# Second-half FFN weights: the hi/lo split of w13 is kept in DRAM and reloaded, and low-rank products open some accumulation groups

A Trainium2 kernel in raw Bass, reviewed for correctness before it was run.

## The reference

~~~python
import numpy as np
import jax
import jax.numpy as jnp
def _softmax(x, axis=-1):
    return jax.nn.softmax(x, axis=axis)
def _gelu(x):
    return jax.nn.gelu(x, approximate=True)
def _silu(x):
    return jax.nn.silu(x)
def _sigmoid(x):
    return jax.nn.sigmoid(x)
def _layernorm(x, axis=-1, eps=1e-05):
    m = jnp.mean(x, axis=axis, keepdims=True)
    v = jnp.var(x, axis=axis, keepdims=True)
    return (x - m) / jnp.sqrt(v + eps)
def _scatter_add(tgt, idx, src, axis=0):
    return tgt.at[idx].add(src)
def _segment_sum(src, seg, n):
    return jax.ops.segment_sum(src, seg, n)
kernel_name = 'mk_seq_postln_d1_jaxref_r4_c45933'
def setup_inputs(seed: int=0):
    np.random.seed(seed)
    _w = jnp.asarray
    def _L0_attn_setup():
        import jax, jax.numpy as jnp
        import numpy as np
        K_FACTOR = 0.5
        key = jax.random.key(seed)
        k1, k2, k3, k4 = jax.random.split(key, 4)
        B, S, H, I = (1, 512, 1024, 2752)
        x = jax.random.normal(k1, (B, S, H), dtype=jnp.float32)
        w_gate = jax.random.normal(k2, (I, H), dtype=jnp.float32) * 0.02
        w_up = jax.random.normal(k3, (I, H), dtype=jnp.float32) * 0.02
        w_down = jax.random.normal(k4, (H, I), dtype=jnp.float32) * 0.02
        return {'x': x, 'w_gate': w_gate, 'w_up': w_up, 'w_down': w_down}
    _L0_attn_in = _L0_attn_setup()
    def _L0_ffn_setup():
        import jax, jax.numpy as jnp
        import numpy as np
        LORA_SCALING = 1.0 / 2.0
        def _qlora_linear(x, wq, A, B):
            w = jnp.tile(wq, (1, 4))
            base = x @ w.T
            lora = x @ A.T @ B.T
            return base + lora * LORA_SCALING
        key = jax.random.key(seed)
        ks = jax.random.split(key, 10)
        d, h, r = (1024, 2752, 2)
        return {'x': jax.random.normal(ks[0], (16, 1, d), dtype=jnp.float32), 'w1q': jax.random.normal(ks[1], (h, d // 4), dtype=jnp.float32) * 0.02, 'a1': jax.random.normal(ks[2], (r, d), dtype=jnp.float32) * 0.02, 'b1': jax.random.normal(ks[3], (h, r), dtype=jnp.float32) * 0.02, 'w3q': jax.random.normal(ks[4], (h, d // 4), dtype=jnp.float32) * 0.02, 'a3': jax.random.normal(ks[5], (r, d), dtype=jnp.float32) * 0.02, 'b3': jax.random.normal(ks[6], (h, r), dtype=jnp.float32) * 0.02, 'w2q': jax.random.normal(ks[7], (d, h // 4), dtype=jnp.float32) * 0.02, 'a2': jax.random.normal(ks[8], (r, h), dtype=jnp.float32) * 0.02, 'b2': jax.random.normal(ks[9], (d, r), dtype=jnp.float32) * 0.02}
    _L0_ffn_in = _L0_ffn_setup()
    _d = {'L0_attn_x': _L0_attn_in['x'], 'L0_attn_w_gate': _L0_attn_in['w_gate'], 'L0_attn_w_up': _L0_attn_in['w_up'], 'L0_attn_w_down': _L0_attn_in['w_down'], 'L0_ffn_w1q': _L0_ffn_in['w1q'], 'L0_ffn_a1': _L0_ffn_in['a1'], 'L0_ffn_b1': _L0_ffn_in['b1'], 'L0_ffn_w3q': _L0_ffn_in['w3q'], 'L0_ffn_a3': _L0_ffn_in['a3'], 'L0_ffn_b3': _L0_ffn_in['b3'], 'L0_ffn_w2q': _L0_ffn_in['w2q'], 'L0_ffn_a2': _L0_ffn_in['a2'], 'L0_ffn_b2': _L0_ffn_in['b2']}
    _x0 = _d['L0_attn_x']
    _d['L0_attn_x'] = jax.random.normal(jax.random.fold_in(jax.random.key(seed), 1), (2, 1024, 1024), dtype=_x0.dtype)
    del _x0
    return _d
def reference(L0_attn_x, L0_attn_w_gate, L0_attn_w_up, L0_attn_w_down, L0_ffn_w1q, L0_ffn_a1, L0_ffn_b1, L0_ffn_w3q, L0_ffn_a3, L0_ffn_b3, L0_ffn_w2q, L0_ffn_a2, L0_ffn_b2):
    def _L0_attn_ref(x, w_gate, w_up, w_down):
        import jax, jax.numpy as jnp
        import numpy as np
        K_FACTOR = 0.5
        s = jax.nn.silu(jnp.einsum('bsh,ih->bsi', x, w_gate))
        B, S, I = s.shape
        k = int(K_FACTOR * I)
        _, idx = jax.lax.top_k(-jnp.abs(s), k)
        flat = s.reshape(B * S, I)
        rows = jnp.arange(B * S)[:, None]
        flat = flat.at[rows, idx.reshape(B * S, k)].set(0.0)
        s = flat.reshape(B, S, I)
        s = s * jnp.einsum('bsh,ih->bsi', x, w_up)
        return jnp.einsum('bsi,hi->bsh', s, w_down)
    def _L0_ffn_ref(x, w1q, a1, b1, w3q, a3, b3, w2q, a2, b2):
        import jax, jax.numpy as jnp
        import numpy as np
        LORA_SCALING = 1.0 / 2.0
        def _qlora_linear(x, wq, A, B):
            w = jnp.tile(wq, (1, 4))
            base = x @ w.T
            lora = x @ A.T @ B.T
            return base + lora * LORA_SCALING
        gate = jax.nn.silu(_qlora_linear(x, w1q, a1, b1))
        up = _qlora_linear(x, w3q, a3, b3)
        return _qlora_linear(gate * up, w2q, a2, b2)
    x = L0_attn_x
    x = _layernorm(x + _L0_attn_ref(x, L0_attn_w_gate, L0_attn_w_up, L0_attn_w_down), axis=-1)
    x = _layernorm(x + _L0_ffn_ref(x, L0_ffn_w1q, L0_ffn_a1, L0_ffn_b1, L0_ffn_w3q, L0_ffn_a3, L0_ffn_b3, L0_ffn_w2q, L0_ffn_a2, L0_ffn_b2), axis=-1)
    return x
_drawn_inputs = setup_inputs
def setup_inputs(seed=0):
    import zlib
    import numpy as np
    out = dict(_drawn_inputs(seed))
    spreads = {}
    factors = {'L0_ffn_a1': 8.0,
     'L0_ffn_b1': 8.0,
     'L0_ffn_a3': 8.0,
     'L0_ffn_b3': 8.0,
     'L0_ffn_a2': 8.0,
     'L0_ffn_b2': 8.0}
    for name, (base, spread) in spreads.items():
        noise = np.random.default_rng([zlib.crc32(name.encode()), seed]).standard_normal(out[name].shape)
        drawn = base * np.exp(spread * noise) if base else spread * noise
        out[name] = jnp.asarray(drawn.astype(out[name].dtype))
    for name, factor in factors.items():
        out[name] = (out[name] * factor).astype(out[name].dtype)
    return out
~~~

## The kernel before

This version passed the check below.

Parts that the change does not touch are left out, as marked.

~~~python
from contextlib import ExitStack
import concourse.bass as bass
from concourse import mybir
F32 = mybir.dt.float32
F32R = mybir.dt.float32r
I8 = mybir.dt.int8
I32 = mybir.dt.int32
ALU = mybir.AluOpType
ACT = mybir.ActivationFunctionType
AX = mybir.AxisListType
P = 128
TOK, H, I = 2048, 1024, 2752
TB = 512
NB = TOK // TB
NT = TB // P
KH = H // P
CW = 512
WIDTHS = (CW, CW, CW, CW, 384, 320)
NJ = len(WIDTHS)
FIRST = [sum(WIDTHS[:j]) for j in range(NJ)]
assert sum(WIDTHS) == I
EW = 344
KEEP_FROM = I // 2
NC = -(-I // P)
TAIL = I - (NC - 1) * P
SQ = 32
GROUPS = P // SQ
RING = 5
SETS = [list(range(FIRST[j] // P, -(-(FIRST[j] + WIDTHS[j]) // P))) for j in range(NJ)]
ROUNDS = 6
BIG = 1.0e30
EPS = 1e-5
NG = NJ * KH
ND = 2 * NC
Y_ROWS = NT * H // TB
YC = NC - Y_ROWS
J_Y = next(j for j in range(NJ) if SETS[j][-1] >= YC)
J_ORDER = list(range(J_Y, NJ)) + list(range(J_Y - 1, -1, -1))
D_ORDER = [c for j in J_ORDER for c in SETS[j][::-1]]
Y_USED = 2 * (NC - SETS[J_Y][0])
assert TAIL == P // 2 and sorted(D_ORDER) == list(range(NC))
J_LAST = [J_Y - 1] + [j for j in J_ORDER if j != J_Y - 1]
D_LAST = [c for j in J_LAST for c in SETS[j][::-1]]
Y_USED_LAST = Y_USED + 2 * len(SETS[J_Y - 1])
XF_BANKS = ((4, 6, 5), (2, 3, 7), (5, 6, 7))
FOLDED = [(0, 0), (0, 1), (1, 0), (1, 1), (0, 2), (1, 2), (2, 0), (2, 1), (2, 2)]
Q4 = 4
HQ = H // Q4
KQ = HQ // P
IQ = I // Q4
CQ = -(-IQ // P)
LASTQ = IQ - (CQ - 1) * P
PAIR = 2 * LASTQ
R = 2
LORA = 0.5
STEPS = (CQ - 1) * Q4 + Q4 // 2
IB = (CQ - 1) * Q4 * P + Q4 // 2 * PAIR
T2 = PAIR
LR = T2 + R
assert T2 % 32 == 0 and LR <= P
NW2 = 2 * CQ
UP = 32
QUAD = (0, UP, 2 * UP, 3 * UP)
LX = QUAD[-1] + 3 * R
PAIRS = STEPS // 2
FOLDS = 2 * CQ
SENT_0 = (16, 20, 24, 32, 36, 43)
CAST_0 = (21, 25, 29, 37, 41, 47)
A_AT, A_LAST = (8, 11, 12, 13), (6, 8, 10, 12)
TOKENS_AT, TOKENS_LAST = (14, 15, 21, 24), (13, 14, 24, 28)
STORE_AT, STORE_LAST = (19, 22, 30, 31), (22, 25, 30, 35)
def sent_at(b, n):
    first = SENT_0 if b == 0 else [KH * (j + 2) - 1 for j in range(NJ)]
    at = [(j, n - f) for j, f in enumerate(first)]
    twos = {2: (0, 1), 3: (2, 3)}
    ones = {2: (0,), 3: (1,), 4: (2,), 5: (3,)}
    return [(j, k, (twos if b == 0 or j == NJ - 1 else ones).get(k, ())) for j, k in at if 0 <= k < GROUPS + 2]
def cast_at(b, n):
    first = CAST_0 if b == 0 else [KH * (j + 2) + (6 if j < NJ - 1 else 4) for j in range(NJ)]
    return [(j, n - f) for j, f in enumerate(first) if f <= n < f + NT]
def width(j):
    return WIDTHS[j]
# ... lines 83 to 90 left out
LAST_D = down_at(NB - 1)
USED2 = LAST_D + ND
def rows_of(c):
    return P if c < CQ - 1 else PAIR
def rows2_of(c):
    return P if c < CQ - 1 else LR
def steps_of(c):
    return Q4 if c < CQ - 1 else Q4 // 2
def number(h, p, bb):
    return 2 * PAIRS * h + 2 * p + bb
def ends(p):
    return p % 2 == 1 or p == PAIRS - 1
def place(m):
    c = m // Q4
    return c, m - Q4 * c, rows_of(c)
class Steps:
    def __init__(self, eng, sem):
# ... lines 108 to 112 left out
    def done(self):
        self.eng.wait_ge(self.sem, self.base + self.n)
    def done_apart(self, passed):
        self.done()
        self.eng.sem_inc(passed, 1)
    def loop(self, i, per):
        self.outer.append((self.base, self.n))
        self.base, self.n = self.base + self.n + i * per, 0
    def end(self, per, count):
        assert self.n == per, (self.n, per)
        base, n = self.outer.pop()
        self.base, self.n = base, n + per * count
def program(nc, xT, xtok, wg, wu, wd, w13, w2, a13, arow, a2, b1, b3, out):
    x1 = nc.dram_tensor("x1", (NB, P, NT, H), F32, kind="Internal").ap()
    folded = nc.dram_tensor("folded", (3, P, NT * HQ), F32, kind="Internal").ap()
    turning = nc.dram_tensor("turning", (NB, NJ, P, NT * CW), F32, kind="Internal").ap()
    with ExitStack() as ctx:
        def sem(name):
            return ctx.enter_context(nc.semaphore(name))
        room = 212600
        arena = ctx.enter_context(nc.sbuf_tensor("arena", [P, room], I8))
        start = nc.sbuf_base - room if nc.sbuf_base >= room else 0
        at = {"next": start}
        def sb(name, shape, dt, size, offset=None):
            n = size
            for d in shape[1:]:
                n *= d
            o = at["next"] if offset is None else offset
            if offset is None:
                at["next"] = -(-(o + n) // 32) * 32
                assert at["next"] <= start + room, (name, at["next"] - start)
# ... lines 144 to 227 left out
        hq1l = put("hq1l", [P, CQ, TB], F32R)
        w13h = put("w13h", [P, 2, 2, 512], F32R)
        assert over["at"] <= at["sgn"]
        hqh, hql = (hq0h, hq1h), (hq0l, hq1l)
        fold = (sb("fold0", [P, CQ, TB], F32, 4, offset=at["hq0l"]), sb("fold1", [P, CQ, TB], F32, 4, offset=at["hq1l"]))
        w13_in_place = sb("w13_in_place", [P, 2, 2, 512], F32, 4, offset=at["w13l"])
        ya = (sb("ya0", [P, 2, H], F32, 4, offset=at["w13l"]), sb("ya1", [P, 2, H], F32, 4, offset=at["w13h"]))
        over["at"] = at["sgn"]
        x1T = put("x1T", [P, 2, KH, P], F32)
        xf = put("xf", [P, KQ, P], F32)
        rep2 = put("rep2", [P, NT, P], F32)
        assert over["at"] <= at["ident"]
# ... lines 240 to 256 left out
        psum = ctx.enter_context(nc.psum_tensor("banks", [P, 8, 512], F32))
        banks = [psum[:, i, :] for i in range(8)]
        raw_in = [sem(f"raw_in{i}") for i in range(RING)]
        w13_in = [[sem(f"w13_in{i}{w}") for w in range(2)] for i in range(2)]
        x_raw = [sem(f"x_raw{i}") for i in range(KH)]
        x_hi, x_lo = sem("x_hi"), sem("x_lo")
# ... lines 263 to 265 left out
        g_done, g_freed = sem("g_done"), sem("g_freed")
        u0_copied, w0_ready = sem("u0_copied"), sem("w0_ready")
        u_done, u_freed = sem("u_done"), sem("u_freed")
        squares_done, t_hi, t_lo = sem("squares_done"), sem("t_hi"), sem("t_lo")
        t_out = sem("t_out")
        t_in = [sem(f"t_in{i}") for i in range(2)]
        d_done, d_evac = sem("d_done"), sem("d_evac")
        probe, signs = sem("probe"), sem("signs")
        flag_ready = sem("flag_ready")
        x_in, ve_ready, rstd_ready, nb_ready, norm_done, x1_out = (
            sem("x_in"), sem("ve_ready"), sem("rstd_ready"), sem("nb_ready"), sem("norm_done"), sem("x1_out"))
        xa_in = [sem(f"xa_in{i}") for i in range(2)]
        small_in, b_zero, b_in, b_ready, sel_ready = (
            sem("small_in"), sem("b_zero"), sem("b_in"), sem("b_ready"), sem("sel_ready"))
        l_fold = sem("l_fold")
        w13_hi, w13_lo, w13_used = sem("w13_hi"), sem("w13_lo"), sem("w13_used")
        x1t_done, x1t_ready, t1_done, l_ready = sem("x1t_done"), sem("x1t_ready"), sem("t1_done"), sem("l_ready")
        gg_done, uu_done, s_done, h_done, f_done = (
            sem("gg_done"), sem("uu_done"), sem("s_done"), sem("h_done"), sem("f_done"))
        xs_ready = sem("xs_ready")
        a_in, tok_done, xf_out, xf_in = sem("a_in"), sem("tok_done"), sem("xf_out"), sem("xf_in")
        xt_in = [sem(f"xt_in{i}") for i in range(2)]
        rep_ready, xf_turned, xs0_hi, xs0_ready = sem("rep_ready"), sem("xf_turned"), sem("xs0_hi"), sem("xs0_ready")
        acc_ready, t2_done, t2_ready = sem("acc_ready"), sem("t2_done"), sem("t2_ready")
        qh_done, ql_done, e_done, e_evac, out_done = (
            sem("qh_done"), sem("ql_done"), sem("e_done"), sem("e_evac"), sem("out_done"))
        y_in = [sem(f"y_in{i}") for i in range(2)]
        passed_dve, passed_pool, passed_pe, passed_sp = (
            sem("passed_dve"), sem("passed_pool"), sem("passed_pe"), sem("passed_sp"))
        exact_s = sem("exact_s")
        consts, dve_s, act_s, pool_s = sem("consts"), sem("dve_s"), sem("act_s"), sem("pool_s")
        block = ctx.enter_context(nc.Block())
        FRONT, BACK = slice(0, NT - 1), slice(NT - 1, NT)
        def ring(n, cols=CW):
            return slice(n % RING * CW, n % RING * CW + cols)
        J_A = next(j for j in range(NJ) if FIRST[j] + width(j) > I - H)
        def in_chunk(j, t):
            o = NT * FIRST[j] + t * width(j)
            return slice(o, o + width(j))
        def cols(j):
            return slice(FIRST[j], FIRST[j] + width(j))
        def h_part(h, j, g):
            n = len(SETS[j]) * P
# ... lines 309 to 315 left out
        def _(sp):
            def load(n, src, cols):
                if n >= RING:
                    sp.wait_ge(pe_used, n - RING + 1)
                sp.sem_inc(passed_sp, 1)
                sp.dma_start(w_in_place[:, ring(n, cols)], src).then_inc(raw_in[n % RING], 16)
            def load_gu(w, base, i):
                load(base + i, w[i, :, 0:width(i // KH)], width(i // KH))
            def load_x(b, k):
                if b:
                    sp.wait_ge(pe_used, gate_at(b) - KH + k + 1)
                sp.sem_inc(passed_sp, 1)
                sp.dma_start(x_in_place[:, k, :], xT[b, :, k * TB:(k + 1) * TB]).then_inc(x_raw[k], 16)
            def send_squares(b, n):
                for j, k, back in sent_at(b, n):
                    o, m = SETS[j][0] * TB, len(SETS[j]) * P
                    bounce = turning[b, j, :, 0:GROUPS * m]
                    if k == 0:
                        sp.wait_ge(squares_done, NT * (NJ * b + j + 1))
                        sp.sem_inc(passed_sp, 1)
                        sp.dma_start(bounce, squares[:, o:o + GROUPS * m]).then_inc(t_out, 16)
                    if back:
# ... lines 338 to 391 left out
            def x_tiles(b):
                sp.wait_ge(pe_used, down_at(b) + (Y_USED if b < NB - 1 else Y_USED_LAST))
                sp.sem_inc(passed_sp, 1)
                sp.dma_start(y[:, :, :], xtok[b, :, :, :]).then_inc(x_in, 16)
            load_gate(0)
# ... lines 397 to 417 left out
            def load_xa(b, t):
                sp.wait_ge(x1_out, 16 * NT * (b + 1))
                sp.sem_inc(passed_sp, 1)
                if t < 2:
                    sp.wait_ge(xf_turned, (6, 9)[t])
                else:
                    sp.wait_ge(x1t_done, t - 1)
                sp.sem_inc(passed_sp, 1)
                sp.dma_start(xa[:, (t + 1) % 2, :], x1[b, :, t, :]).then_inc(xa_in[t % 2], 16)
            def load_xf(b):
                sp.wait_ge(xf_out, 16 * NT * (b + 1))
                sp.sem_inc(passed_sp, 1)
                if b == 2:
                    sp.wait_ge(xf_turned, 2)
                    sp.sem_inc(passed_sp, 1)
                sp.dma_start(xa[:, b % 2, :], folded[b, :, :]).then_inc(xf_in, 16)
            def load_13(h, p):
                n = PAIRS * h + p
                if n >= 2:
                    sp.wait_ge(w13_used, n - 1)
                else:
                    sp.wait_ge(pe_used, LAST_D + Y_USED_LAST)
                if h and p < 2:
                    sp.sem_inc(passed_sp, 1)
                    sp.wait_ge(out_done, 16 * NT * (2 * h - 1))
                for w in range(2):
                    sp.sem_inc(passed_sp, 1)
                    sp.dma_start(w13_in_place[:, n % 2, w, :], w13[p, w, :, :]).then_inc(w13_in[n % 2][w], 16)
            def load_y(b):
                if b % 2 == 0:
                    sp.wait_ge(w13_used, PAIRS * (b // 2 + 1))
                    sp.sem_inc(passed_sp, 1)
                    for i in range(2):
                        sp.dma_start(ya[i][:, :, :], x1[b, :, 2 * i:2 * i + 2, :]).then_inc(y_in[0], 16)
                else:
                    if b == 1:
                        sp.wait_ge(x1_out, 16 * NT * NB)
                    else:
                        sp.wait_ge(out_done, 16 * NT * (b - 1))
                    sp.sem_inc(passed_sp, 1)
                    sp.dma_start(y[:, :, :], x1[b, :, :, :]).then_inc(y_in[1], 16)
            for d in range(ND):
                load_d(NB - 1, d)
                send_squares(NB - 1, NG + d)
                tokens_at(NB, d, A_LAST, STORE_LAST, TOKENS_LAST)
                if d == 5:
                    sp.wait_ge(pe_used, LAST_D)
                if 5 <= d < 5 + 2 * NW2 and d % 2:
                    load_w2((d - 5) // 2)
                if 12 <= d < 18:
                    load_b((d - 12) // 2, d % 2)
                if d == 18:
                    load_small()
                if d in (33, 35):
                    load_xf((d - 33) // 2)
                if d == 34:
                    x_tiles(NB - 1)
            for p in range(2):
                load_13(0, p)
            for h in range(2):
                for p in range(2, PAIRS):
                    load_13(h, p)
                    if h == 0 and p == PAIRS - 2:
                        load_xf(2)
                    if h and p == PAIRS - 2:
                        load_y(3)
                load_y(2 * h)
                if h == 0:
                    load_xa(3, 0)
                    load_y(1)
                    for t in range(1, NT):
                        load_xa(3, t)
                    for p in range(2):
                        load_13(1, p)
            sp.wait_ge(out_done, 16 * NT * NB)
        @block.gpsimd
        def _(pool):
            nc.gpsimd.memset(ident[:], 0.0).then_inc(pool_s, 1)
            pool.wait_ge(pool_s, 1)
            nc.gpsimd.affine_select(out=ident[:], in_=ident[:], compare_op=ALU.not_equal, fill=1.0, base=0,
                                    pattern=[[-1, P]], channel_multiplier=1).then_inc(consts, 1)
            nc.gpsimd.iota(iota8[:], pattern=[[1, 8]], base=0, channel_multiplier=0,
                           allow_small_or_imprecise_dtypes=True).then_inc(consts, 1)
            nc.gpsimd.memset(mhalf[:], -0.5).then_inc(pool_s, 1)
            pool.wait_ge(pool_s, 2)
# ... lines 503 to 526 left out
            def low_gate(b):
                for i in range(NG):
# ... lines 529 to 531 left out
                    if b == 1 and KH <= i < KH + NT:
                        gate_times_up(NJ - 1, i - KH)
            def inv_std(n, whole=slice(0, NT)):
                pool.wait_ge(ve_ready, n + 1)
                nc.gpsimd.tensor_tensor(rstd[:, whole], ve[:, whole], mhalf[:, whole], ALU.pow).then_inc(rstd_ready, 1)
# ... lines 537 to 550 left out
            for d in range(ND):
                low_d(NB - 1, d)
                if d >= ND - NW2:
                    e = d - (ND - NW2)
                    c, sl, rows = e // 2, slice((e % 2) * 512, (e % 2 + 1) * 512), rows2_of(e // 2)
                    pool.wait_ge(w2_hi, e + 1)
                    less(w2h[0:rows, c, sl], w2l[0:rows, c, sl], w2_in_place[0:rows, c, sl], w2_lo)
            def low_13(h, p):
                n = PAIRS * h + p
                for w in range(2):
                    pool.wait_ge(w13_hi, 2 * n + w + 1)
                    less(w13h[:, n % 2, w, :], w13l[:, n % 2, w, :], w13_in_place[:, n % 2, w, :], w13_lo)
            def low_q(h, c, bb):
                rows = rows_of(c)
                pool.wait_ge(qh_done, FOLDS * h + 2 * c + bb + 1)
                nc.gpsimd.tensor_tensor(hql[bb][0:rows, c, :], fold[bb][0:rows, c, :], hqh[bb][0:rows, c, :].bitcast(F32),
                                        ALU.subtract).then_inc(ql_done, 1)
            def pairs(h):
                for p in range(PAIRS):
                    if p < PAIRS - 1:
                        low_13(h, p + 1)
                    if p and ends(p - 1):
                        low_q(h, (p - 1) // 2, 1)
                    if ends(p):
                        low_q(h, p // 2, 0)
                low_q(h, CQ - 1, 1)
            low_13(0, 0)
            pairs(0)
            inv_std(NB - 1)
            inv_std(NB)
            low_13(1, 0)
            inv_std(NB + 1)
            pairs(1)
            inv_std(NB + 2)
            inv_std(2 * NB - 1, FRONT)
            inv_std(2 * NB, BACK)
        @block.scalar
        def _(act):
            st = Steps(act, act_s)
            def high(landed, count, hi, piece):
                act.wait_ge(landed, count)
                nc.scalar.copy(hi, piece).then_inc(hi_done, 1)
            def high_ring(n, cols):
                high(raw_in[n % RING], 16 * (n // RING + 1), wh[:, ring(n, cols)], w_in_place[:, ring(n, cols)])
            def high_gu(base, i):
                high_ring(base + i, width(i // KH))
# ... lines 597 to 601 left out
            def evac(b, j):
                if b >= 2 and j == J_A:
                    act.wait_ge(tok_done, NT * (b - 1))
                for t in range(NT):
# ... lines 606 to 611 left out
                    dst = s0[:, in_chunk(j, t)] if b == 0 else v[:, t, cols(j)]
                    nc.scalar.activation(dst, banks[2 * t + j % 2][:, 0:width(j)], ACT.Silu).then_inc(g_freed, 1)
            def gate(b):
                for j in range(NJ):
# ... lines 616 to 668 left out
            def copy_u(j):
                for t in range(NT):
                    if t < NT - 1:
                        act.wait_ge(u_done, 3 * j + t + 1)
                    else:
                        act.wait_ge(pe_used, up_at(0) + KH * (j + 1))
                    nc.scalar.copy(w0[:, in_chunk(j, t)], banks[2 * t + j % 2][:, 0:width(j)]).then_inc(u0_copied, 1)
            def up_0(i):
                high_gu(up_at(0), i)
# ... lines 678 to 717 left out
            for d in range(ND):
                high_d(NB - 1, d)
                turned(NB - 1, NG + d)
                if d == 32:
                    act.wait_ge(tok_done, 3 * NT)
                    act.wait_ge(b_in, 16 * 12)
                    nc.scalar.mul(b13[0:LX, :], braw[0:LX, :], LORA).then_inc(b_ready, 1)
                if d >= ND - NW2 - 2 and d < ND - 2:
                    e = d - (ND - NW2 - 2)
                    c, sl, rows = e // 2, slice((e % 2) * 512, (e % 2 + 1) * 512), rows2_of(e // 2)
                    act.wait_ge(w2_raw[e], 16)
                    nc.scalar.copy(w2h[0:rows, c, sl], w2_in_place[0:rows, c, sl]).then_inc(w2_hi, 1)
            def high_13(h, p):
                n = PAIRS * h + p
                for w in range(2):
                    act.wait_ge(w13_in[n % 2][w], 16 * (n // 2 + 1))
                    if n == 0 and w == 0:
                        act.wait_ge(pe_used, USED2)
                    nc.scalar.copy(w13h[:, n % 2, w, :], w13_in_place[:, n % 2, w, :]).then_inc(w13_hi, 1)
            def high_xf(b, k):
                act.wait_ge(xf_turned, FOLDED.index((b, k)) + 1)
                nc.scalar.copy(xsh[:, b % 2, k, :], banks[XF_BANKS[b][k]]).then_inc(xs0_hi, 1)
            def turned_x(i):
                act.wait_ge(x1t_done, i + 1)
                if i >= 2:
                    act.wait_ge(t1_done, i - 1)
                    act.wait_ge(l_fold, i - 1)
                for n in range(2):
                    nc.scalar.copy(x1T[:, i % 2, 4 * n:4 * n + 4, :].rearrange("p k t -> p (k t)"), banks[5 + n])\
                        .then_inc(x1t_ready, 1)
            def high_q(h, c, bb):
                rows = rows_of(c)
                act.wait_ge(f_done, FOLDS * h + 2 * c + bb + 1)
                nc.scalar.copy(hqh[bb][0:rows, c, :], fold[bb][0:rows, c, :]).then_inc(qh_done, 1)
            def pairs(h):
                for p in range(PAIRS):
                    if p < PAIRS - 1:
                        high_13(h, p + 1)
                    rows = rows_of(p // 2)
                    for bb in range(2):
                        s = number(h, p, bb)
                        if p == bb == 0:
                            if h == 0:
                                act.wait_ge(b_ready, 2)
                            else:
                                act.wait_ge(l_fold, NT)
                        act.wait_ge(gg_done, 2 * (s + 1))
                        if s:
                            act.wait_ge(h_done, s)
                        nc.scalar.activation(sg[0:rows, :, :], psum[0:rows, 4 * (s % 2):4 * (s % 2) + 2, :], ACT.Silu)\
                            .then_inc(s_done, 1)
                        if bb == 1 and ends(p):
                            high_q(h, p // 2, 0)
# ... lines 771 to 777 left out
            def second(b):
                if b == 0:
                    for k in range(KQ):
                        high_xf(2, k)
                    act.wait_ge(nb_ready, NB)
                    for t in range(NT):
                        norm_x1(NB - 1, t)
                for t in range(NT):
                    if b == 1:
                        turned_x(t)
                    if b % 2 and t < 2:
                        if t == 0:
                            act.wait_ge(nb_ready, NB + b)
                        norm_out(b - 1, 2 * t)
                        norm_out(b - 1, 2 * t + 1)
                if b == 1:
                    high_13(1, 0)
            high_13(0, 0)
            for b in range(2):
                for k in range(KQ):
                    high_xf(b, k)
            pairs(0)
            second(0)
            second(1)
            pairs(1)
            second(2)
            second(3)
            for n, tiles in ((2 * NB - 1, range(NT - 1)), (2 * NB, (NT - 1,))):
                act.wait_ge(nb_ready, n + 1)
                for t in tiles:
                    norm_out(NB - 1, t)
        @block.vector
        def _(dve):
            st = Steps(dve, dve_s)
            es = Steps(dve, exact_s)
            EXACT = 2 + 31 * (5 + NT) + NT + 1 + NT * (1 + 7 * (I // EW))
            V = nc.vector
# ... lines 815 to 865 left out
            def search(b):
# ... lines 867 to 895 left out
                Q = I // 2
# ... lines 897 to 983 left out
            def take_down(b1, n):
                dve.wait_ge(x_in, 16 * (b1 + 1))
                for t in range(NT):
# ... lines 987 to 990 left out
                    s = y[:, t, n * 512:(n + 1) * 512]
                    V.tensor_tensor(s, banks[2 * t + n][:, :], s, ALU.add).then_inc(d_evac, 1)
                dve.wait_ge(d_evac, 8 * b1 + 4 * (n + 1))
            def norm_sums(n, tile, tiles=range(NT), whole=slice(0, NT)):
                for t in tiles:
                    for i in range(2):
# ... lines 997 to 999 left out
                if tiles[-1] == whole.stop - 1:
# ... lines 1001 to 1004 left out
                    V.tensor_scalar(ve[:, whole], mv[:, whole, 1], EPS, None, ALU.add).then_inc(ve_ready, 1)
            def norm_bias(n, whole=slice(0, NT)):
                dve.wait_ge(rstd_ready, n + 1)
                V.scalar_tensor_tensor(out=nbias[:, whole], in0=mv[:, whole, 0], scalar=-1.0, in1=rstd[:, whole], op0=ALU.mult,
# ... lines 1009 to 1017 left out
            def take_up(b):
                masked(b, 0)
                for j in range(NJ):
                    for t in range(NT):
# ... lines 1022 to 1025 left out
                        else:
                            dve.wait_ge(pe_used, up_at(b) + KH * (j + 1))
                        V.tensor_tensor(s, banks[2 * t + j % 2][:, 0:width(j)], s, ALU.mult).then_inc(u_freed, 1)
                    turn(b, j)
                    if j < NJ - 1:
# ... lines 1031 to 1138 left out
            def fold_x(b, t):
                i = t
                dve.wait_ge(x1t_ready, 2 * (i + 1))
                if t == 0:
                    dve.wait_ge(uu_done, 4 * PAIRS)
                if i:
                    dve.wait_ge(xs_ready, i)
# ... lines 1146 to 1168 left out
            def pair(h, p, bb):
                s, c, rows = number(h, p, bb), p // 2, rows_of(p // 2)
                st.done()
                dve.wait_ge(uu_done, 2 * (s + 1))
                dve.wait_ge(s_done, s + 1)
                V.tensor_tensor(h2[0:rows, :, :], psum[0:rows, 4 * (s % 2) + 2:4 * (s % 2) + 4, :], sg[0:rows, :, :], ALU.mult)\
                    .then_inc(h_done, 1)
                dve.wait_ge(h_done, s + 1)
                total = fold[bb][0:rows, c, :]
                if p % 2 == 0:
# ... lines 1179 to 1201 left out
            def low_rank_h(b):
# ... lines 1203 to 1208 left out
                st.done()
                V.tensor_tensor(lo, banks[4][T2:LR, :], hi.bitcast(F32), ALU.subtract).then_inc(t2_ready, 1)
            def take_out(b, t):
                if t == 0:
                    dve.wait_ge(y_in[b % 2], (32, 16)[b % 2] * (b // 2 + 1))
                for n in range(2):
                    dve.wait_ge(e_done, 2 * NT * b + 2 * t + n + 1)
                    s = y_tile(b, t)[:, n * 512:(n + 1) * 512]
                    V.tensor_tensor(s, banks[2 * (t % 2) + n][:, :], s, ALU.add).then_inc(e_evac, 1)
            def pairs(h):
                for p in range(PAIRS):
# ... lines 1220 to 1258 left out
        def _(pe):
            pe.wait_ge(consts, 2)
            def three(dst, ah, al, bh, bl, start, stop):
                nc.tensor.matmul(dst, ah, bh, start=start, stop=False)
                nc.tensor.matmul(dst, ah, bl, start=False, stop=False)
                return nc.tensor.matmul(dst, al, bh, start=False, stop=stop)
            def chunk(b, base, j, done, first_waits, takes_x=False):
                for i in range(KH):
                    n = base + KH * j + i
# ... lines 1268 to 1337 left out
            for i in range(24):
                nc.tensor.transpose(banks[7][:, 0:P], ident[:, :], ident[:, :])
            gate(0)
            up_0()
# ... lines 1342 to 1349 left out
            def turn_folded(b, k):
# ... lines 1351 to 1353 left out
                else:
                    pe.wait_ge(h_done, 2 * PAIRS)
                pe.sem_inc(passed_pe, 1)
                if k < KQ:
                    pe.wait_ge(xf_in, 16 * (b + 1))
                else:
                    pe.wait_ge(rep_ready, 6 * (b + 1) if b == 2 else 12)
                for t in range(NT):
                    if k < KQ:
                        src = xa[:, b % 2, t * HQ + k * P:t * HQ + (k + 1) * P]
                    else:
                        src = rep[:, b, t, :] if b < 2 else rep2[:, t, :]
                    ins = nc.tensor.transpose(banks[bank][:, t * P:(t + 1) * P], src, ident[:, :])
                ins.then_inc(xf_turned, 1)
            def turn_x(i):
                pe.wait_ge(xa_in[i % 2], 16 * (i // 2 + 1))
                if i == 0:
                    pe.wait_ge(xs0_ready, 3 * KQ)
                else:
                    pe.wait_ge(x1t_ready, 2 * i)
                for k in range(KH):
                    ins = nc.tensor.transpose(banks[5 + k // 4][:, (k % 4) * P:(k % 4 + 1) * P],
                                              xa[:, (i + 1) % 2, k * P:(k + 1) * P], ident[:, :])
                ins.then_inc(x1t_done, 1)
            def low_rank(i):
                t = i
                pe.wait_ge(x1t_ready, 2 * (i + 1))
                pe.sem_inc(passed_pe, 1)
                if t == 0:
                    pe.wait_ge(l_ready, 3)
                    pe.sem_inc(passed_pe, 1)
                for k in range(KH):
                    ins = nc.tensor.matmul(banks[7][0:LX, t * P:(t + 1) * P], a13s[:, k, :], x1T[:, i % 2, k, :],
                                           start=k == 0, stop=k == KH - 1)
                ins.then_inc(t1_done, 1)
            def pair(h, p, bb):
                s, c, rows, n = number(h, p, bb), p // 2, rows_of(p // 2), PAIRS * h + p
                if p == 0 and h == 0:
                    pe.wait_ge(xs0_ready, KQ * (bb + 1))
                    if bb == 0:
                        pe.wait_ge(d_evac, 8 * NB)
                    else:
                        pe.wait_ge(l_ready, 2)
                    pe.sem_inc(passed_pe, 1)
                elif p == 0:
                    if bb == 0:
                        pe.wait_ge(xs0_ready, 3 * KQ)
                        pe.wait_ge(l_ready, 3)
                    else:
                        pe.wait_ge(xs_ready, NT)
                    pe.sem_inc(passed_pe, 1)
                    pe.wait_ge(x1t_ready, 2 * NT)
                    if bb:
                        pe.wait_ge(t2_ready, 2)
                    pe.sem_inc(passed_pe, 1)
                xh, xl = xsh[:, bb, :, :], xsl[:, bb, :, :]
                for w in range(2):
                    if bb == 0:
                        pe.wait_ge(w13_lo, 2 * n + w + 1)
                        pe.sem_inc(passed_pe, 1)
                    if p:
                        pe.wait_ge((s_done, h_done)[w], s - 1)
                        pe.sem_inc(passed_pe, 1)
                    for i in range(2):
                        if h and p == bb == 0:
                            pe.wait_ge(e_evac, 4 * NT - 3 + 2 * w + i)
                            pe.sem_inc(passed_pe, 1)
                        if h and p == 0 and bb == w == i == 1:
                            pe.wait_ge(l_ready, 4)
                            pe.sem_inc(passed_pe, 1)
                        if h == p == bb == i == 0 and w == 1:
                            pe.wait_ge(xs0_ready, 2 * KQ)
                            pe.sem_inc(passed_pe, 1)
                        dst = banks[4 * (s % 2) + 2 * w + i][0:rows, :]
                        for k in range(KQ):
                            mm = slice(k * 256 + i * P, k * 256 + i * P + rows)
                            ins = three(dst, w13h[:, n % 2, w, mm], w13l[:, n % 2, w, mm], xh[:, k, :], xl[:, k, :],
                                        k == 0, False)
                if bb == 1:
                    ins.then_inc(w13_used, 1)
                if h == p == bb == 0:
                    pe.wait_ge(l_ready, 1)
                    pe.sem_inc(passed_pe, 1)
                for i in range(2):
                    mm = slice((2 * p + i) * P, (2 * p + i) * P + rows) if p < PAIRS - 1 else \
                        slice(2 * p * P + i * rows, 2 * p * P + (i + 1) * rows)
                    for w, done in enumerate((gg_done, uu_done)):
                        p0 = QUAD[2 * i + w]
                        nc.tensor.matmul(banks[4 * (s % 2) + 2 * w + i][0:rows, :], b13[p0:p0 + 3 * R, mm],
                                         lx[p0:p0 + 3 * R, bb, :], start=False, stop=True).then_inc(done, 1)
            def low_rank_h(b):
                pe.wait_ge(acc_ready, b + 1)
                pe.sem_inc(passed_pe, 1)
                if b % 2 == 0:
                    pe.wait_ge(s_done, number(b // 2, PAIRS - 1, 1) + 1)
                else:
                    pe.wait_ge(t2_ready, b)
                pe.sem_inc(passed_pe, 1)
                for r in range(R):
                    ins = nc.tensor.matmul(banks[4][0:LR, :], sel[:, r, :], acc[:, b % 2, r, :], start=r == 0, stop=r == R - 1)
                ins.then_inc(t2_done, 1)
            def down_2(b):
                h, bb = b // 2, b % 2
                def bank_waits(t):
                    if bb == 0 and t < 2:
                        pe.wait_ge(h_done, number(h, PAIRS - 1, 0) + 1)
                    else:
                        pe.wait_ge(e_evac, 2 * (NT * b + t - 1))
                    pe.sem_inc(passed_pe, 1)
                def product(t, n, c):
                    rows, w, tt = rows2_of(c), slice(n * 512, (n + 1) * 512), slice(t * P, (t + 1) * P)
                    ins = three(banks[2 * (t % 2) + n][:, :], hqh[bb][0:rows, c, tt], hql[bb][0:rows, c, tt], w2h[0:rows, c, w],
                                w2l[0:rows, c, w], c == 0, c == CQ - 1)
                    if c == CQ - 1:
# ... lines 1468 to 1471 left out
                def turn_next(t):
                    if b == 0 and t == 0:
                        for k in range(KQ + 1):
                            turn_folded(2, k)
                    if b == 1:
# ... lines 1477 to 1481 left out
                pe.wait_ge(ql_done, FOLDS * h + 2 * (CQ - 1) + bb)
                pe.sem_inc(passed_pe, 1)
                all_but_last(0, 0)
                all_but_last(0, 1)
# ... lines 1486 to 1490 left out
                pe.wait_ge(t2_ready, b + 1)
                pe.sem_inc(passed_pe, 1)
                product(0, 0, CQ - 1)
                product(0, 1, CQ - 1)
# ... lines 1495 to 1520 left out
def kernel(L0_attn_x, L0_attn_w_gate, L0_attn_w_up, L0_attn_w_down, L0_ffn_w1q, L0_ffn_a1, L0_ffn_b1, L0_ffn_w3q,
# ... lines 1522 to 1576 left out
    aps = [nc.dram_tensor(n, a.shape, F32, kind="ExternalInput").ap() for n, a in arrays.items()]
    o = nc.dram_tensor("out_y", (NB, P, NT, H), F32, kind="ExternalOutput").ap()
# ... lines 1579 to 1583 left out
~~~

## The change

The first half of the feed-forward stage already splits each w13 tile into a rounded high part and a low remainder. This version stores both parts in a DRAM tensor, `split13`, and in the second half loads them straight into `w13h` and `w13l`, so ScalarE and GpSimd no longer repeat the split. The tensor engine then waits on the load semaphores directly, and `uu_done` replaces `w13_used` as the signal that a slot is free. For odd-numbered products of the second half after the first pair, the small low-rank matmuls open the PSUM group and the main products close it.

~~~diff
--- before.py
+++ after.py
@@ -124,8 +124,9 @@
         self.base, self.n = base, n + per * count
 def program(nc, xT, xtok, wg, wu, wd, w13, w2, a13, arow, a2, b1, b3, out):
     x1 = nc.dram_tensor("x1", (NB, P, NT, H), F32, kind="Internal").ap()
     folded = nc.dram_tensor("folded", (3, P, NT * HQ), F32, kind="Internal").ap()
+    split13 = nc.dram_tensor("split13", (PAIRS, 2, 2, P, 512), F32, kind="Internal").ap()
     turning = nc.dram_tensor("turning", (NB, NJ, P, NT * CW), F32, kind="Internal").ap()
     with ExitStack() as ctx:
         def sem(name):
             return ctx.enter_context(nc.semaphore(name))
@@ -277,9 +278,10 @@
         xa_in = [sem(f"xa_in{i}") for i in range(2)]
         small_in, b_zero, b_in, b_ready, sel_ready = (
             sem("small_in"), sem("b_zero"), sem("b_in"), sem("b_ready"), sem("sel_ready"))
         l_fold = sem("l_fold")
-        w13_hi, w13_lo, w13_used = sem("w13_hi"), sem("w13_lo"), sem("w13_used")
+        w13_out = sem("w13_out")
+        w13_hi, w13_lo = sem("w13_hi"), sem("w13_lo")
         x1t_done, x1t_ready, t1_done, l_ready = sem("x1t_done"), sem("x1t_ready"), sem("t1_done"), sem("l_ready")
         gg_done, uu_done, s_done, h_done, f_done = (
             sem("gg_done"), sem("uu_done"), sem("s_done"), sem("h_done"), sem("f_done"))
         xs_ready = sem("xs_ready")
@@ -433,20 +435,33 @@
                 sp.dma_start(xa[:, b % 2, :], folded[b, :, :]).then_inc(xf_in, 16)
             def load_13(h, p):
                 n = PAIRS * h + p
                 if n >= 2:
-                    sp.wait_ge(w13_used, n - 1)
+                    sp.wait_ge(uu_done, 4 * (n - 1))
                 else:
                     sp.wait_ge(pe_used, LAST_D + Y_USED_LAST)
                 if h and p < 2:
                     sp.sem_inc(passed_sp, 1)
                     sp.wait_ge(out_done, 16 * NT * (2 * h - 1))
+                if h == 0 and p >= 2:
+                    sp.sem_inc(passed_sp, 1)
+                    sp.wait_ge(w13_out, 16 * 4 * (p - 1))
                 for w in range(2):
                     sp.sem_inc(passed_sp, 1)
-                    sp.dma_start(w13_in_place[:, n % 2, w, :], w13[p, w, :, :]).then_inc(w13_in[n % 2][w], 16)
+                    if h == 0:
+                        sp.dma_start(w13_in_place[:, n % 2, w, :], w13[p, w, :, :]).then_inc(w13_in[n % 2][w], 16)
+                    else:
+                        sp.dma_start(w13h[:, n % 2, w, :].bitcast(F32), split13[p, w, 0]).then_inc(w13_in[n % 2][w], 16)
+                        sp.dma_start(w13l[:, n % 2, w, :].bitcast(F32), split13[p, w, 1]).then_inc(w13_in[n % 2][w], 16)
+            def keep_13(p):
+                sp.wait_ge(w13_lo, 2 * (p + 1))
+                for w in range(2):
+                    sp.sem_inc(passed_sp, 1)
+                    sp.dma_start(split13[p, w, 0], w13h[:, p % 2, w, :].bitcast(F32)).then_inc(w13_out, 16)
+                    sp.dma_start(split13[p, w, 1], w13l[:, p % 2, w, :].bitcast(F32)).then_inc(w13_out, 16)
             def load_y(b):
                 if b % 2 == 0:
-                    sp.wait_ge(w13_used, PAIRS * (b // 2 + 1))
+                    sp.wait_ge(uu_done, 4 * PAIRS * (b // 2 + 1))
                     sp.sem_inc(passed_sp, 1)
                     for i in range(2):
                         sp.dma_start(ya[i][:, :, :], x1[b, :, 2 * i:2 * i + 2, :]).then_inc(y_in[0], 16)
                 else:
@@ -473,15 +488,21 @@
                 if d == 34:
                     x_tiles(NB - 1)
             for p in range(2):
                 load_13(0, p)
+            keep_13(0)
             for h in range(2):
                 for p in range(2, PAIRS):
                     load_13(h, p)
+                    if h == 0:
+                        keep_13(p - 1)
                     if h == 0 and p == PAIRS - 2:
                         load_xf(2)
                     if h and p == PAIRS - 2:
                         load_y(3)
+                if h == 0:
+                    keep_13(PAIRS - 1)
+                    sp.wait_ge(w13_out, 16 * 4 * PAIRS)
                 load_y(2 * h)
                 if h == 0:
                     load_xa(3, 0)
                     load_y(1)
@@ -566,9 +587,9 @@
                 nc.gpsimd.tensor_tensor(hql[bb][0:rows, c, :], fold[bb][0:rows, c, :], hqh[bb][0:rows, c, :].bitcast(F32),
                                         ALU.subtract).then_inc(ql_done, 1)
             def pairs(h):
                 for p in range(PAIRS):
-                    if p < PAIRS - 1:
+                    if h == 0 and p < PAIRS - 1:
                         low_13(h, p + 1)
                     if p and ends(p - 1):
                         low_q(h, (p - 1) // 2, 1)
                     if ends(p):
@@ -577,9 +598,8 @@
             low_13(0, 0)
             pairs(0)
             inv_std(NB - 1)
             inv_std(NB)
-            low_13(1, 0)
             inv_std(NB + 1)
             pairs(1)
             inv_std(NB + 2)
             inv_std(2 * NB - 1, FRONT)
@@ -750,9 +770,9 @@
                 act.wait_ge(f_done, FOLDS * h + 2 * c + bb + 1)
                 nc.scalar.copy(hqh[bb][0:rows, c, :], fold[bb][0:rows, c, :]).then_inc(qh_done, 1)
             def pairs(h):
                 for p in range(PAIRS):
-                    if p < PAIRS - 1:
+                    if h == 0 and p < PAIRS - 1:
                         high_13(h, p + 1)
                     rows = rows_of(p // 2)
                     for bb in range(2):
                         s = number(h, p, bb)
@@ -790,9 +810,9 @@
                             act.wait_ge(nb_ready, NB + b)
                         norm_out(b - 1, 2 * t)
                         norm_out(b - 1, 2 * t + 1)
                 if b == 1:
-                    high_13(1, 0)
+                    pass
             high_13(0, 0)
             for b in range(2):
                 for k in range(KQ):
                     high_xf(b, k)
@@ -1385,8 +1405,19 @@
                 for k in range(KH):
                     ins = nc.tensor.matmul(banks[7][0:LX, t * P:(t + 1) * P], a13s[:, k, :], x1T[:, i % 2, k, :],
                                            start=k == 0, stop=k == KH - 1)
                 ins.then_inc(t1_done, 1)
+            def low_rank_terms(h, p, bb, first):
+                s, rows = number(h, p, bb), rows_of(p // 2)
+                for i in range(2):
+                    mm = slice((2 * p + i) * P, (2 * p + i) * P + rows) if p < PAIRS - 1 else \
+                        slice(2 * p * P + i * rows, 2 * p * P + (i + 1) * rows)
+                    for w, done in enumerate((gg_done, uu_done)):
+                        p0 = QUAD[2 * i + w]
+                        ins = nc.tensor.matmul(banks[4 * (s % 2) + 2 * w + i][0:rows, :], b13[p0:p0 + 3 * R, mm],
+                                               lx[p0:p0 + 3 * R, bb, :], start=first, stop=not first)
+                        if not first:
+                            ins.then_inc(done, 1)
             def pair(h, p, bb):
                 s, c, rows, n = number(h, p, bb), p // 2, rows_of(p // 2), PAIRS * h + p
                 if p == 0 and h == 0:
                     pe.wait_ge(xs0_ready, KQ * (bb + 1))
@@ -1405,14 +1436,23 @@
                     pe.wait_ge(x1t_ready, 2 * NT)
                     if bb:
                         pe.wait_ge(t2_ready, 2)
                     pe.sem_inc(passed_pe, 1)
+                first = h == 1 and p > 0 and bb == 1
+                if first:
+                    pe.wait_ge(s_done, s - 1)
+                    pe.wait_ge(h_done, s - 1)
+                    pe.sem_inc(passed_pe, 1)
+                    low_rank_terms(h, p, bb, True)
                 xh, xl = xsh[:, bb, :, :], xsl[:, bb, :, :]
                 for w in range(2):
-                    if bb == 0:
+                    if bb == 0 and h == 0:
                         pe.wait_ge(w13_lo, 2 * n + w + 1)
                         pe.sem_inc(passed_pe, 1)
-                    if p:
+                    elif bb == 0:
+                        pe.wait_ge(w13_in[n % 2][w], 16 * ((PAIRS + 1 - n % 2) // 2) + 32 * ((p + 2) // 2 if p % 2 == 0 else (p + 1) // 2))
+                        pe.sem_inc(passed_pe, 1)
+                    if p and not first:
                         pe.wait_ge((s_done, h_done)[w], s - 1)
                         pe.sem_inc(passed_pe, 1)
                     for i in range(2):
                         if h and p == bb == 0:
@@ -1427,21 +1467,16 @@
                         dst = banks[4 * (s % 2) + 2 * w + i][0:rows, :]
                         for k in range(KQ):
                             mm = slice(k * 256 + i * P, k * 256 + i * P + rows)
                             ins = three(dst, w13h[:, n % 2, w, mm], w13l[:, n % 2, w, mm], xh[:, k, :], xl[:, k, :],
-                                        k == 0, False)
-                if bb == 1:
-                    ins.then_inc(w13_used, 1)
+                                        k == 0 and not first, first and k == KQ - 1)
+                        if first:
+                            ins.then_inc((gg_done, uu_done)[w], 1)
                 if h == p == bb == 0:
                     pe.wait_ge(l_ready, 1)
                     pe.sem_inc(passed_pe, 1)
-                for i in range(2):
-                    mm = slice((2 * p + i) * P, (2 * p + i) * P + rows) if p < PAIRS - 1 else \
-                        slice(2 * p * P + i * rows, 2 * p * P + (i + 1) * rows)
-                    for w, done in enumerate((gg_done, uu_done)):
-                        p0 = QUAD[2 * i + w]
-                        nc.tensor.matmul(banks[4 * (s % 2) + 2 * w + i][0:rows, :], b13[p0:p0 + 3 * R, mm],
-                                         lx[p0:p0 + 3 * R, bb, :], start=False, stop=True).then_inc(done, 1)
+                if not first:
+                    low_rank_terms(h, p, bb, False)
             def low_rank_h(b):
                 pe.wait_ge(acc_ready, b + 1)
                 pe.sem_inc(passed_pe, 1)
                 if b % 2 == 0:
~~~

## The check

The check is the build for the chip, then a run in the instruction-level simulator with its race detector on. The run must end, and the outputs must be finite and agree with the reference within bounds. The ways it can end:

A. it passes
B. a data race: two accesses to the same memory (SBUF, PSUM or DRAM) that nothing orders, a PSUM bank conflict among them
C. a semaphore race: a wait that different increments can meet, or an increment or clear that is not ordered with a wait and can change what the wait sees
D. deadlock or hang: instructions wait on each other for ever, whether the build finds the cycle, the simulator stops, or the run times out
E. NaN or inf turns up in an output or on the way
F. wrong values: finite, but they differ from the reference by more than the check allows
G. a read of memory that was never written or still holds another tile's data, or an access out of bounds
H. the build refuses the kernel: no space, an operand or instruction that the hardware rules do not allow, or a check of the builder such as low-precision accumulation
I. the chip stops the program with an error

## The review, before the run

Constants: IQ=688, CQ=6, STEPS=22, PAIRS=11, KQ=2. The slot is n%2 with n=11h+p, so in the second half even p uses slot 1 and odd p uses slot 0.

**w13_in counts.** In the first half slot 0 gets six loads (96) and slot 1 gets five (80). `16 * ((PAIRS + 1 - n % 2) // 2)` gives 96 and 80. In the second half each (p, w) adds 32. The PE term is 32·1 at p=0, 32·2 at p=2, 32·1 at p=1 and 32·2 at p=3, which matches. Every wait needs the full total of both DMAs. The next load into the slot is issued only after `uu_done`, so no later increment can fill the count.

**uu_done in place of w13_used.** Each product s adds two, so each pair adds four. `uu_done >= 4*(n-1)` means pairs 0..n-2 are finished, and n-2 is the slot's previous occupant. On the ordinary path the last increment is on a low-rank matmul issued after the main ones. On the `first` path it is on the final main matmul (w=1, i=1). Matmuls complete in program order, so the weight reads are over in both cases. `load_y` waits for 44 and 88, the ends of the two halves.

**keep_13.** It waits for `w13_lo >= 2(p+1)`, which covers GpSimd's write and, through `w13_hi`, ScalarE's write. `load_13(0,p)` waits for `w13_out >= 64(p-1)`. Exactly keeps 0..p-2 have been issued by then, so the wait is a full drain. ScalarE's next write of `w13h` follows that load through `w13_in`.

**ya over w13l/w13h.** `sp.wait_ge(w13_out, 16 * 4 * PAIRS)` (704) precedes `load_y(0)`, and it also orders the `split13` writes before the reads. The second-half loads for p<2 still wait for `out_done >= 64`, so the output DMAs have left both overlays.

**Deadlock.** SP now blocks in `keep_13(p-1)` before `load_13(0,p+1)`. That keep needs only the split of p-1, which GpSimd and ScalarE perform before PE's pair p-1. No cycle forms. The transition order (`load_y(0)`, `load_xa`, `load_y(1)`, `load_13(1,·)`) is unchanged.

**PSUM.** The `first` path waits for `s_done` and `h_done >= s-1`, so all four banks of s-2 have been read. The four opening matmuls go to four different banks. The main products run with `start=False` and stop at k=1. The Trainium skill's PSUM page says a start clears the has_written bits of only its own bank and quadrants, so no group clears another. `gg_done` and `uu_done` still get two each per s. `lx` is ready, because `l_ready >= 4` was awaited at p=0.

**Lost side orderings.** GpSimd's removed `low_13(1,0)` also ordered `inv_std(NB+1)` after ScalarE's block-0 `norm_out`. ScalarE runs `turned_x(2)` and `turned_x(3)` after those calls, and VectorE's `fold_x` waits on `x1t_ready` for them. If `fold_x` precedes the last `norm_sums` of block 1, `ve_ready` carries the order. That call site is in omitted lines. The n=3 to n=4 and n=6 to n=7 transitions never had this help, so VectorE very likely already has an ordering of its own.

**Types.** The Trainium skill's DMA page says a float32r destination always casts, which the SP queue cannot do. The code uses `.bitcast(F32)` on the SBUF side of every copy, so the copies are plain. The values were already rounded when stored, so numerics hold.

The place of least trust is `sp.dma_start(w13h[:, n % 2, w, :].bitcast(F32), ...)`. An F32 write now feeds an F32R matmul operand through the same tensor. Visible F32 writes into F32R storage previously went through separate alias tensors such as `w13_in_place`. A build check that wants a rounding producer would refuse this. No page or line shown states such a check.

Semaphore count is unchanged, SBUF use is unchanged, and `split13[p, w, 0]` is a plain [128, 512] block.

Chances: A 58%, B 9%, C 4%, D 4%, E 1%, F 4%, G 2%, H 17%, I 1%.

Forecast: A

## The result

The version passed the check. It also gave the right result on a Trainium2 chip.

## An earlier try

An earlier version of this change read memory that it had not written, or went out of bounds:

~~~text
RuntimeError: Attempt to read data for sbuf tensor w13_high_119 (id: 77) accessed memory that's potentially conflicting with
  - w13h_115 (line 146, 
~~~

From that version to this one:

~~~diff
--- before.py
+++ after.py
@@ -226,19 +226,18 @@
         w13l = put("w13l", [P, 2, 2, 512], F32R)
         assert over["at"] <= at["xTh"]
         over["at"] = at["wh"]
         hq1l = put("hq1l", [P, CQ, TB], F32R)
         w13h = put("w13h", [P, 2, 2, 512], F32R)
         assert over["at"] <= at["sgn"]
         hqh, hql = (hq0h, hq1h), (hq0l, hq1l)
         fold = (sb("fold0", [P, CQ, TB], F32, 4, offset=at["hq0l"]), sb("fold1", [P, CQ, TB], F32, 4, offset=at["hq1l"]))
         w13_in_place = sb("w13_in_place", [P, 2, 2, 512], F32, 4, offset=at["w13l"])
-        w13_high = sb("w13_high", [P, 2, 2, 512], F32, 4, offset=at["w13h"])
         ya = (sb("ya0", [P, 2, H], F32, 4, offset=at["w13l"]), sb("ya1", [P, 2, H], F32, 4, offset=at["w13h"]))
         over["at"] = at["sgn"]
         x1T = put("x1T", [P, 2, KH, P], F32)
         xf = put("xf", [P, KQ, P], F32)
         rep2 = put("rep2", [P, NT, P], F32)
         assert over["at"] <= at["ident"]
         over["at"] = at["sgn"]
         sg = put("sg", [P, 2, TB], F32)
         h2 = put("h2", [P, 2, TB], F32)
@@ -445,26 +444,26 @@
                     sp.wait_ge(out_done, 16 * NT * (2 * h - 1))
                 if h == 0 and p >= 2:
                     sp.sem_inc(passed_sp, 1)
                     sp.wait_ge(w13_out, 16 * 4 * (p - 1))
                 for w in range(2):
                     sp.sem_inc(passed_sp, 1)
                     if h == 0:
                         sp.dma_start(w13_in_place[:, n % 2, w, :], w13[p, w, :, :]).then_inc(w13_in[n % 2][w], 16)
                     else:
-                        sp.dma_start(w13_high[:, n % 2, w, :], split13[p, w, 0]).then_inc(w13_in[n % 2][w], 16)
-                        sp.dma_start(w13_in_place[:, n % 2, w, :], split13[p, w, 1]).then_inc(w13_in[n % 2][w], 16)
+                        sp.dma_start(w13h[:, n % 2, w, :].bitcast(F32), split13[p, w, 0]).then_inc(w13_in[n % 2][w], 16)
+                        sp.dma_start(w13l[:, n % 2, w, :].bitcast(F32), split13[p, w, 1]).then_inc(w13_in[n % 2][w], 16)
             def keep_13(p):
                 sp.wait_ge(w13_lo, 2 * (p + 1))
                 for w in range(2):
                     sp.sem_inc(passed_sp, 1)
-                    sp.dma_start(split13[p, w, 0], w13_high[:, p % 2, w, :]).then_inc(w13_out, 16)
-                    sp.dma_start(split13[p, w, 1], w13_in_place[:, p % 2, w, :]).then_inc(w13_out, 16)
+                    sp.dma_start(split13[p, w, 0], w13h[:, p % 2, w, :].bitcast(F32)).then_inc(w13_out, 16)
+                    sp.dma_start(split13[p, w, 1], w13l[:, p % 2, w, :].bitcast(F32)).then_inc(w13_out, 16)
             def load_y(b):
                 if b % 2 == 0:
                     sp.wait_ge(uu_done, 4 * PAIRS * (b // 2 + 1))
                     sp.sem_inc(passed_sp, 1)
                     for i in range(2):
                         sp.dma_start(ya[i][:, :, :], x1[b, :, 2 * i:2 * i + 2, :]).then_inc(y_in[0], 16)
                 else:
                     if b == 1:
                         sp.wait_ge(x1_out, 16 * NT * NB)
~~~

## Why

**Counts used below.** `PAIRS` is 11. A pair has n = 11h + p and its slot is n % 2, so in the second half even p uses slot 1 and odd p uses slot 0.

**One tensor name per byte.** The earlier try decides this point. It read the high part through an alias, `w13_high`, placed at the offset of `w13h`. The simulator refused "Attempt to read data for sbuf tensor w13_high_119" as conflicting with `w13h_115`.

In that try the only reads of `w13_high` are the DMAs of `keep_13`, and the bytes had last been written under the name `w13h`. The passing version reads `w13h[:, p % 2, w, :].bitcast(F32)` and `w13l[...]` likewise, so reader and last writer are one tensor.

The second half loads through the same views, and the tensor engine then reads `w13h` and `w13l`. `w13_in_place` stays legal in the first half. The DMA writes it and the splitting engines read it before `w13l` overwrites the bytes. Loading the second half through the aliases would probably have met the same refusal at the matmul; not run.

**The drain before a slot is reloaded.** `sp.wait_ge(w13_out, 16 * 4 * (p - 1))` runs in `load_13(0, p)`. At p = 2 only `keep_13(0)` has been issued, which is four DMAs, or 64. The wait is for 64. At p = 10, keeps 0 to 8 give 576, and the wait is for 576.

The wait is therefore always for everything issued. With `keep_13(p - 1)` placed ahead of `load_13(h, p)`, two keeps could be in flight and the count could be reached by a mix of them; not run.

**The turn between halves.** When the loop ends, keeps 9 and 10 may still be reading. `sp.wait_ge(w13_out, 16 * 4 * PAIRS)` waits for 704 before `load_y(0)` writes `ya` over both buffers. The same wait puts the last `split13` writes, those of keeps 9 and 10, before their reads; the waits in `load_13(0, p)` already cover keeps 0 to 8. Without it, no wait on `w13_out` would cover keeps 9 and 10; not run.

**Load counts.** The first half leaves `w13_in` at 96 in slot 0 (six loads) and at 80 in slot 1 (five). The base term `16 * ((PAIRS + 1 - n % 2) // 2)` gives 96 and 80.

Each second-half trip adds 32, because two DMAs share the semaphore. The tensor engine waits for 112 at p = 0, 128 at p = 1 and 144 at p = 2. A step of 16 would have let it start with one part not landed; not run.

**`uu_done` as the release.** Each product adds two and each pair adds four, so `4 * (n - 1)` means that pairs 0 to n − 2 are finished. On the new path the last increment sits on the main matmul for w = 1, i = 1. On the old path it sits on the last low-rank matmul. Both follow every weight read in the tensor engine's order.

**Groups opened by the low-rank matmul.** Before `low_rank_terms(h, p, bb, True)` the engine waits for `s_done` and `h_done` at s − 1, so product s − 2 has left its four banks. The four opening matmuls go to four different banks and cover the same rows as the main products. The main products get `k == 0 and not first`, which is False, so they add. On the chip, leaving that start at `k == 0` would have overwritten the low-rank term; not run.

**What is not settled.** The removed `low_13(1, 0)` stood between two `inv_std` calls on GpSimd. In the run that passed, the race detector reported no order lost without it. Whether a VectorE line supplies that order cannot be seen, because the lines concerned are left out.

## On a chip

A simulator pass alone would leave open the real timing of the DMA copies through `split13`, and any accumulation slip that the simulator does not model, since on the chip such slips give wrong numbers and no error. Here the version also gave the right result on a Trainium2 chip, so what remains open includes timing on other runs, about which nothing is shown.

## The review in hindsight

The forecast of A was right. It rested on counts worked with numbers: 96 and 80 as the bases of `w13_in`, full drains of `w13_out`, four increments of `uu_done` per pair, and the wait for 704 before `load_y(0)`.

The review misjudged one weight, at its place of least trust. It wrote, correctly for the lines shown, that "Visible F32 writes into F32R storage previously went through separate alias tensors such as `w13_in_place`", and from that feared a build check that wants a rounding producer, with 17% on H. The bitcast was accepted, so no such check refused it. The earlier try shows a different rule, which the review did not name: bytes written as `w13h` were refused when read through an alias.

The before-code keeps to that rule. `w13_in_place` is read only between its DMA and the write of `w13l`; the matmul reads `w13l`, never the alias. Asking under which name each byte was last written would have cleared the bitcast line of that fault. It would not have answered the question of a rounding producer, which the build settled.

The paragraph on lost side orderings ended at "very likely", which was fair given the lines left out.

## What to carry to other kernels

When a new DMA copies a buffer that overlays another, ask under which tensor name each byte was last written, and read it under that name. A bitcast view of the owner passed here where an overlapping alias was refused. When one semaphore counts several DMAs, check at each wait that no mix of them can reach the target early, as at the `w13_out` waits here, whose target equals everything issued so far, since the Trainium skill's DMA page warns that a partial count does not say which bytes have landed. When another matmul becomes the opener of an accumulation group, check that the start flag has moved to it, that the stop flag and the completion increment have moved to the matmul that now closes the group, that the waits for the bank's last readers and for the opener's operands now precede it, and that it covers the rows and columns the later products add to.
